# A change to a kernel

A Trainium2 kernel in Tile. Each change is traced through the code before it is run; then its result is given, and at the end why.

## The inputs

From the reference program:

~~~python
kernel_name = 'mk_conv_attn_hybrid_d2_conv_nchw96_99bd79'
~~~

The reference program's inputs, by name, type and shape:

~~~text
x: float32 [32, 96, 56, 56]
L0_conv_w1: float32 [576, 96]
L0_conv_g1: float32 [576]
L0_conv_b1: float32 [576]
L0_conv_m1: float32 [576]
L0_conv_v1: float32 [576]
L0_conv_wdw: float32 [576, 1, 3, 3]
L0_conv_gdw: float32 [576]
L0_conv_bdw: float32 [576]
L0_conv_mdw: float32 [576]
L0_conv_vdw: float32 [576]
L0_conv_w2: float32 [96, 576]
L0_conv_g2: float32 [96]
L0_conv_b2: float32 [96]
L0_conv_m2: float32 [96]
L0_conv_v2: float32 [96]
L1_attn_w1: float32 [192, 96]
L1_attn_bn1_gamma: float32 [192]
L1_attn_bn1_beta: float32 [192]
L1_attn_bn1_mean: float32 [192]
L1_attn_bn1_var: float32 [192]
L1_attn_r: float32 [192, 192]
L1_attn_i: float32 [192, 192]
L1_attn_rb: float32 [192]
L1_attn_ib: float32 [192]
L1_attn_w2: float32 [96, 192]
L1_attn_bn2_gamma: float32 [96]
L1_attn_bn2_beta: float32 [96]
L1_attn_bn2_mean: float32 [96]
L1_attn_bn2_var: float32 [96]
L1_ffn_W1: float32 [384, 96]
L1_ffn_b1: float32 [384]
L1_ffn_W2: float32 [96, 384]
L1_ffn_b2: float32 [96]
~~~

## The kernel

This version passes the check below. Parts that the changes do not touch are left out, as marked.

~~~python
import heapq
from contextlib import ExitStack
import numpy as np
import concourse.bass as bass
import concourse.tile as tile
from concourse import mybir
from concourse.masks import make_identity
from concourse._compat import with_exitstack
F32 = mybir.dt.float32
F16 = mybir.dt.float16
BF16 = mybir.dt.bfloat16
F8 = mybir.dt.float8e5
# ... lines 13 to 16 left out
C = 96
HD = 576
S = 56
NT = S * S
HA = 192
HF = 384
SK = 2 * S
NP = S // 2
R = 28
XR = R + 1
W = R * S
XW = XR * S
NK = 4
G = 7
RP = R // 2
EPS = 1e-5
KD = SK + 2
TAPS = [(0, 0)] + [(a, b) for a in (-1, 0, 1) for b in (-1, 0, 1) if (a, b) != (0, 0)]
def dft_constants():
# ... lines 36 to 43 left out
    wa = np.zeros((2, S, 2, 2, NP))
    for b in range(2):
        wa[b, :, b] = a1
    wb = np.zeros((2, S, NP, 2, S))
# ... lines 48 to 59 left out
    wb = wb.reshape(2, NP, 2, NP, 2, S).transpose(0, 2, 1, 3, 4, 5)
    q = t * S * np.outer(n, n)
    wc = np.zeros((2, S, 2, S))
    wc[0, :, 0], wc[1, :, 0] = np.cos(q), -np.sin(q)
    wc[0, :, 1], wc[1, :, 1] = np.sin(q), np.cos(q)
    ws = np.zeros((2, S, 2, S))
    ws[0, :NP, 0], ws[1, :NP, 0] = np.cos(p0).T, -np.sin(p0).T
    ws[1, 0, 0] = sign
# ... lines 68 to 97 left out
        self.take, self.give, self.late = take, give, late
        self.rank, self.at = rank, at
        self.left = len(after)
        self.next = []
        for a in after:
            a.next.append(self)
class Plan:
    LATE = {"PE": 0.23, "ACT": 0.18, "DVE": 0.15}
# ... lines 106 to 111 left out
    def step(self, engine, cost, emit, after=(), take=(), give=(), late=None, rank=None):
        late = self.LATE.get(engine, 0.1) if late is None else late
        if rank is None:
            rank = self.now
            self.now += self.pace
        s = Step(engine, cost, emit, list(after), list(take), list(give), late, rank, len(self.steps))
        self.steps.append(s)
        return s
    def emit(self):
        ready = {s.engine: [] for s in self.steps}
        idle = dict.fromkeys(ready, True)
        for s in self.steps:
            if not s.left:
                heapq.heappush(ready[s.engine], (s.rank, s.at, s))
        events, count, left = [(0.0, 0, None, None)], 1, len(self.steps)
        while events:
            now = events[0][0]
            while events and events[0][0] <= now:
                _, _, engine, s = heapq.heappop(events)
                if engine:
                    idle[engine] = True
                elif s:
                    for b in s.give:
                        self.free[b] += 1
                    for n in s.next:
                        n.left -= 1
                        if not n.left:
                            heapq.heappush(ready[n.engine], (n.rank, n.at, n))
            for engine, heap in ready.items():
# ... lines 141 to 143 left out
                while heap:
                    item = heapq.heappop(heap)
                    s = item[2]
                    short = {b for b in s.take if self.free[b] < s.take.count(b)}
                    if short or wanted.intersection(s.take):
                        wanted |= short
                        passed.append(item)
# ... lines 151 to 156 left out
                    heapq.heappush(events, (now + s.cost, count, engine, None))
                    heapq.heappush(events, (now + s.cost + s.late, count + 1, None, s))
                    count += 2
# ... lines 160 to 164 left out
def tile_kernel(ctx: ExitStack, tc: tile.TileContext, d: dict, out: bass.AP):
    nc = tc.nc
    nimg = d["x"].shape[0]
    x = d["x"].rearrange("i c a b -> i c (a b)")
    const = ctx.enter_context(tc.tile_pool(name="const", bufs=1))
    psa = ctx.enter_context(tc.tile_pool(name="psa", bufs=3, space=PSUM))
    psw = ctx.enter_context(tc.tile_pool(name="psw", bufs=1, space=PSUM))
    dram = ctx.enter_context(tc.tile_pool(name="scratch", bufs=2, space=DRAM))
    def psum():
        return psa.tile([128, 2, 512], F32, name="ps", tag="ps")
    def slots(ps):
        return ps.rearrange("p j (q w) -> p (j q) w", w=128)
    def cst(shape, name, dt=F32):
        return const.tile(shape, dt, name=name, tag=name)
    def newton(o, s, v, tmp):
        nc.vector.reciprocal(o, s)
# ... lines 181 to 227 stand in the diff
    b2q = cst([C, 1], "b2q")
    band = cst([128, 2, 3, 128], "band")
    gd = cst([KD, G, C], "gd")
# ... lines 231 to 309 stand in the diff
            nc.tensor.matmul(
                ps[0:1, 0, 0:C],
                lhsT=prb[0 : 128 - 64 * j, j : j + 1],
                rhs=w2a[0 : 128 - 64 * j, j, :],
# ... lines 314 to 352 stand in the diff
    HALVES = ((0, 4), (4, G))
    plan = Plan(
        {
            "ps": 3, "pw": 1, "hs": 3, "acc": 7, "product": 3, "hl0": 1, "hl1": 1, "al": 2,
            "xt": 1, "norma": 2, "brief": 3, "xnT": 1, "z": 2, "ya": 1, "wb": 1, "yb": 2,
            "V": 2, "eo": 3, "real": 1, "wd": 1, "gd": 1, "tt": 2, "normf": 2, "u8": 1, "uT": 1,
            "h8": 1, "h16": 2, "y16": 1, "ydr": 4, "gdr": 3, "tdr": 4,
        }
    )
    step = plan.step
    def pe(n, m, passes):
        return passes * max(0.838 * n, 0.872 * m) / 1000
    def act(n, columns=0, source=0.05):
        return source + 0.835 * n / 1000 + 0.093 * columns
    def dve(n, fixed=0.13):
# ... lines 368 to 373 stand in the diff
        def load():
            xs[img, s] = xs_ring[n % 3]
            at = base[s] * S
            nc.sync.dma_start(out=xs[img, s][0:C, :], in_=x[img, :, at : at + XW])
        after = []
        if n >= 3:
            i, t = divmod(n - 3, 2)
            after = [read[i, t], strips[i, t, "hl"]]
        loaded[img, s] = step("SP", 0.1, load, after, late=dma(C * XW), rank=16 * n - 24)
    def unit(img, s, k):
        n = (2 * img + s) * NK + k
# ... lines 385 to 387 left out
        def weight(dr, dc):
            at = 3 * (dr + 1) + dc + 1
            return wdw[:, k, at : at + 1]
        def expand(h):
            def mm():
                if h == 0:
                    u["hs"] = w2.tile([128, XR, S], F32, name="hs", bufs=3)
                u[h] = psum()
                for j in range(2):
                    at = (2 * h + j) * QW
                    nc.tensor.matmul(
                        u[h][:, j, 0:QW],
                        lhsT=w1T[:, 128 * k : 128 * (k + 1)],
                        rhs=xs[img, s][0:C, at : at + QW],
# ... lines 402 to 404 left out
            def evict():
                flat = u["hs"].rearrange("p r c -> p (r c)")
                nc.scalar.activation(
# ... lines 408 to 410 left out
                    bias=b1[:, k : k + 1],
                )
            after = [loaded[img, s]] if h == 0 else [u["first"]]
            e = u["first"] = step("PE", pe(QW, 128, 4), mm, after, ["ps"] + ["hs"] * (h == 0), rank=4 * n + OFF[0] + h)
            return step("ACT", act(2 * QW, 1), evict, [e], [], ["ps"], rank=4 * n + OFF[0] + h)
        e = [expand(0), expand(1)]
        def begin():
            acc[img, s, k] = w1.tile([128, R, S], F32, name="acc", bufs=7)
            nc.scalar.activation(
# ... lines 420 to 422 left out
                scale=weight(up, 0),
                bias=bd[:, k : k + 1],
            )
        def span(dr, dc):
            return max(0, -(o + dr)), min(R, XR - o - dr), max(0, -dc), S - max(0, dc)
        def product(dr):
            def f():
                ra, rb, _, _ = span(dr, 0)
                u["p", dr] = w1.tile([128, R, S], F32, name="product", bufs=3)
                nc.scalar.activation(
                    u["p", dr][:, ra:rb, :], u["hs"][:, ra + o + dr : rb + o + dr, :], AF.Copy, scale=weight(dr, 0)
                )
            return f
        def tap(dr, dc):
            def f():
                ra, rb, ca, cb = span(dr, dc)
                src = u["hs"][:, ra + o + dr : rb + o + dr, ca + dc : cb + dc]
                dst = acc[img, s, k][:, ra:rb, ca:cb]
                nc.vector.scalar_tensor_tensor(dst, src, weight(dr, dc), dst, ALU.mult, ALU.add)
            return f
        def add(to, dr):
            def f():
                ra, rb, _, _ = span(dr, 0)
                t = acc[img, s, k] if to is None else u["p", to]
                nc.gpsimd.dma_start(
                    out=t[:, ra:rb, :].rearrange("p r c -> p (r c)"),
                    in_=u["p", dr][:, ra:rb, :].rearrange("p r c -> p (r c)"),
                    accum_op=ALU.add,
                )
# ... lines 452 to 456 left out
        rest = [q for q in TAPS[1:] if q != (up, 0)]
# ... lines 458 to 460 left out
        for at, q in enumerate(rest):
# ... lines 462 to 466 left out
        ready[img, s, k] = step("ACT", act(W, 0, 0.09), finish, [t], rank=4 * n + OFF[3])
    def last_channels(img, s):
        plan.job(32 * img + 16 * s + START["last"], PACE["last"])
        u = {}
        H = hl[s]
        row = R * s - base[s]
        whole = slice(1 - s, RP + 1 - s)
        def expand():
            xv = xs[img, s].rearrange("p (r c) -> p r c", c=S)
            u["e"] = psum()
            def mm(i, j, at, n):
                a = row + at
                nc.tensor.matmul(
                    u["e"][64 * i : 64 * i + 64, j, (0 if n == 7 else 392) : (392 if n == 7 else 448)],
                    lhsT=w1T[:, NK * 128 :],
# ... lines 482 to 490 left out
            else:
                mm(0, 1, 2 * RP - 1, 1)
        def evict():
            bias = b1[:, NK : NK + 1]
            nc.scalar.activation(
                H[:, whole, :].rearrange("p (j r) c -> p j (r c)", j=2), u["e"][:, :, 0:392], AF.Relu, bias=bias
            )
            at = slice(64 - 64 * s, 128 - 64 * s)
            nc.scalar.activation(
                H[at, RP * s, :], u["e"][at, s, 392:448], AF.Relu, bias=bias[at, :]
            )
        e = step("PE", pe(392, 128, 4) + 0.12, expand, [loaded[img, s]], ["ps", f"hl{s}"])
        strips[img, s, "hl"] = e
        a = step("ACT", act(784, 1) + act(S, 1), evict, [e], [], ["ps"])
        def strip(o, j):
            def f():
                if o == j == 0:
                    acc[img, s, NK] = w1.tile([128, RP, S], F32, name="al", bufs=2)
                    u["d"] = psum()
                pv = u["d"][:, o, 0 : 7 * S].rearrange("p (r c) -> p r c", c=S)
                for dc in (0, -1, 1):
                    ca, cb = max(0, -dc), S - max(0, dc)
                    for t in range(2):
                        at, q = 64 * t, 7 * t + j
                        nc.tensor.matmul(
                            pv[at : at + 64, :, ca:cb],
                            lhsT=band[:, j, dc + 1, 64 * o : 64 * o + 64],
                            rhs=H[:, q : q + 7, ca + dc : cb + dc],
                            start=(j == 0 and dc == 0),
                            stop=(j == 1 and dc == 1),
                            skip_group_check=True,
                        )
            return f
        def finish():
            nc.scalar.activation(
                acc[img, s, NK].rearrange("p (r o) c -> p o r c", o=2),
                u["d"][:, :, 0 : 7 * S].rearrange("p o (r c) -> p o r c", c=S),
                AF.Relu,
                bias=bd[:, NK : NK + 1],
            )
        t = []
# ... lines 532 to 538 stand in the diff
            take = tokens.get("take", []) if n == 0 else []
            give = tokens.get("give", []) if n == len(steps) - 1 else []
            t = [step("DVE", 0.08, f, t, take, give, rank=plan.now)]
            plan.now += CHAIN * plan.pace
        return t
    def norm(u, tag, n, p, after, shift, give):
        stt = nc.vector.scalar_tensor_tensor
        def sums():
            u["st"] = w2.tile([p, n, 6], F32, name=f"st{tag}")
            u["w"], u["sd"], u["d"], u["r"], *m = (
                w2.tile([p, n], F32, name=f"{v}{tag}") for v in ("w", "sd", "d", "r") + ("m",) * shift
# ... lines 550 to 556 left out
        def both(name, at, op):
            return lambda: nc.vector.tensor_tensor(u[name], u["st"][:, :, at], u["st"][:, :, at + 3], op)
        def root():
            nc.scalar.activation(u["sd"], u["w"], AF.Sqrt, scale=1.0 / C)
        t = [step("DVE", 1.12, sums, after, [f"norm{tag}"])]
        if n > G:
            t.append(step("DVE", 1.12, more, t))
        first = [both("d", 1, ALU.subtract), both("w", 2, ALU.add)] + [both("m", 1, ALU.add)] * shift
        t = chain(t, first[:1]) + [s for f in first[1:] for s in chain(t, [f])]
        t = chain(
            t,
            [
                lambda: stt(u["d"], u["d"], C / 4.0, u["d"], ALU.mult, ALU.mult),
                lambda: stt(u["w"], u["d"], C * EPS, u["w"], ALU.add, ALU.add),
# ... lines 571 to 579 left out
        if shift:
            last.append(lambda: stt(u["m"], u["m"], -0.5, u["r"], ALU.mult, ALU.mult))
        return chain(t, last, give=give)
    sent, turns = {}, {}
    def front(img, s):
# ... lines 585 to 587 left out
        def conv(i):
            def f():
                if i == 0:
                    if s == 0:
                        ydr[img] = dram.tile([NP, SK, HA], F32, name="ydr", bufs=4)
                        tdr[img] = dram.tile([2, SK, RP * C], F32, name="tdr", bufs=4)
                    u["t"] = w1.tile([SK, RP, C], F32, name="xt")
                def add(n, t, src, rhs, rows=slice(None), **k):
                    nc.tensor.matmul(
                        u["pw"][0:SK, t, n % 4, 0:C],
                        lhsT=src[rows, (G * t + n) * SK : (G * t + n + 1) * SK],
# ... lines 599 to 602 left out
                if i % 4 == 0:
                    u["pw"] = psw.tile([128, 2, 4, 128], F32, name="pw", tag="pw")
                    n = min(4, G - i)
                    for t in range(2):
                        for m in range(i, i + n):
                            src = xs[img, s][:, x0 : x0 + W]
                            add(m, t, src, ident[0:C, 0:C], start=(m == i), stop=False, is_transpose=True)
                        nc.tensor.matmul(
                            u["pw"][0:SK, t, 0:n, 0:C],
                            lhsT=ones,
                            rhs=shb[:, 0:n, :],
# ... lines 614 to 617 left out
                for t in range(2):
                    for k in range(NK):
                        src = acc[img, s, k].rearrange("p r c -> p (r c)")
                        add(i, t, src, w2T[:, k, :], start=False, stop=False)
                if i in (3, 6):
                    last = acc[img, s, NK].rearrange("p r c -> p (r c)")
                    for n in range(i - i % 4, i + 1):
                        for t in range(2):
                            rows = slice(64 * t, 64 * t + 64)
                            nc.tensor.matmul(
                                u["pw"][0:SK, t, n % 4, 0:C],
                                lhsT=last[rows, n * SK : (n + 1) * SK],
                                rhs=w2T[rows, NK, :],
                                start=False,
                                stop=True,
                                skip_group_check=True,
                            )
            return f
        def evict(a, b):
            def f():
                nc.scalar.activation(
                    u["t"].rearrange("p (t i) c -> p t i c", t=2)[:, :, a:b, :],
                    u["pw"][0:SK, :, 0 : b - a, 0:C],
                    AF.Copy,
                )
# ... lines 643 to 649 stand in the diff
            cost = pe(C, SK, 16) + n * (pe(C, SK, 2) + 0.08)
            if i in (3, 6):
                cost += pe(C, SK, 2 * (i % 4 + 1))
            t = [
                step(
                    "PE",
                    cost,
                    conv(i),
                    t,
                    ["pw"] * (i % 4 == 0) + ["xt"] * (i == 0) + ["ydr", "tdr"] * (s == 0 and i == 0),
# ... lines 660 to 662 left out
            if i in (3, 6):
                a = i - i % 4
                ev.append(step("ACT", act((i + 1 - a) * 2 * C), evict(a, i + 1), t, [], ["pw"]))
        read[img, s] = t[0]
        sent[img, s] = step("SP", 0.1, keep, ev, late=dma(2 * SK * G * C) + 1)
        t = norm(u, "a", RP, SK, ev, False, [])
        for j in range(2):
            mixer_in(img, s, j, u, t)
    def mixer_in(img, s, j, v, after):
        h = 2 * s + j
        u = {}
        def scale():
# ... lines 675 to 681 stand in the diff
            for q in range(G):
                nc.tensor.transpose(pv[0:C, q, 0:SK], u["xn"][:, q, :], ident[0:SK, 0:SK])
        def turned():
            nc.scalar.activation(
                xnT[0:C, :].rearrange("p (q w) -> p q w", w=SK), slots(u["ps"])[0:C, 0:G, 0:SK], AF.Copy
            )
        t = step("PE", pe(SK, C, G), turn, [t], ["ps", "xnT"], ["brief"])
        t = step("ACT", act(G * SK), turned, [t], [], ["ps"])
        def project(i, a, b):
            def f():
                u["p", i] = psum()
                u["z", i] = w2.tile([SK, 4, HA], F32, name="z")
                pv = u["p", i].rearrange("p j (q w) -> p (j q) w", w=256)
                for q in range(a, b):
                    nc.tensor.matmul(
                        pv[0:SK, q - a, 0:HA],
                        lhsT=xnT[:, q * SK : (q + 1) * SK],
                        rhs=watt,
                        start=True,
                        stop=True,
                    )
            return f
        def bend(i, a, b):
            def f():
                pv = u["p", i].rearrange("p j (q w) -> p (j q) w", w=256)
                nc.scalar.activation(u["z", i][:, 0 : b - a, :], pv[0:SK, 0 : b - a, 0:HA], AF.Relu)
            return f
        def spread(i, a, b):
            def f():
                if i == 0:
                    u["ya"] = w1.tile([SK, G, HA], F32, name="ya")
                u["y", i] = psum()
                for j, q in enumerate(range(0, b - a, 2)):
                    e = min(q + 2, b - a)
                    nc.tensor.matmul(
                        u["y", i][0:SK, j, 0 : (e - q) * HA], lhsT=wa, rhs=u["z", i][:, q:e, :], start=True, stop=True
                    )
            return f
        def gather(i, a, b):
            def f():
                ps, ya = u["y", i], u["ya"]
                pv = ps[0:SK, :, 0 : 2 * HA].rearrange("p j (q h) -> p j q h", h=HA)
                if b - a == 4:
                    nc.scalar.activation(
                        ya[:, a:b, :].rearrange("p (j q) h -> p j (q h)", j=2), ps[0:SK, :, 0 : 2 * HA], AF.Copy
                    )
                else:
                    nc.scalar.activation(ya[:, a : a + 2, :], pv[:, 0, :, :], AF.Copy)
                    nc.scalar.activation(ya[:, a + 2 : b, :], pv[:, 1, 0 : b - a - 2, :], AF.Copy)
            return f
        ends = []
        for i, (a, b) in enumerate(HALVES):
            n = b - a
            p = step("PE", pe(HA, SK, 2 * n), project(i, a, b), [t], ["ps", "z"], ["xnT"] * i)
            p = step("ACT", act(n * HA), bend(i, a, b), [p], [], ["ps"])
            p = step("PE", pe(HA, SK, 2 * n), spread(i, a, b), [p] + ends, ["ps"] + ["ya"] * (i == 0), ["z"])
            ends = ends + [step("ACT", act(n * HA, 0, 0.05 + 0.05 * i), gather(i, a, b), [p], [], ["ps"])]
        def send():
            yv = ydr[img].rearrange("g (ri b p) h -> ri b g (p h)", ri=2, b=2)
            for b in range(2):
                for ri in range(2):
                    at = b * S + ri * NP
                    nc.sync.dma_start(
                        out=yv[ri, b, :, h * G * HA : (h + 1) * G * HA],
                        in_=u["ya"][at : at + NP, :, :].rearrange("p q h -> p (q h)"),
                    )
        sent[img, "y", h] = step("SP", 0.3, send, ends, [], ["ya"], late=dma(SK * G * HA))
    def mid(img, half):
        g0 = 2 * G * half
        plan.job(32 * img + START["mid"] + 16 * half, PACE["mid"])
        u = {}
        def matrix():
            u["wb"] = w1.tile([SK, 2 * G, SK], F32, name="wb")
            nc.sync.dma_start(
                out=u["wb"].rearrange("p k m -> p (k m)"), in_=d["wb"][:, g0 * SK : (g0 + 2 * G) * SK]
            )
        def load(t):
            def f():
                u["yb", t] = w2.tile([SK, G, HA], F32, name="yb")
                nc.sync.dma_start(
# ... lines 762 to 768 stand in the diff
            for t in range(2)
        ]
        def spread(part):
            def f():
                u["V", part] = w2.tile([128, G, 2, S], F32, name="V")
                u["eo", part] = w1.tile([128, G, 2, S], F32, name="eo", bufs=3)
                u["X", part] = psum()
                pv = slots(u["X", part])
                for q in range(G):
                    for s in range(2) if part == 2 else (part,):
                        if part == 2:
                            o, lhsT = pv[64 * s : 64 * s + 64, q, 0:SK], u["yb", s][:, q, 128:HA]
                        else:
                            o, lhsT = pv[:, q, 0:SK], u["yb", s][:, q, 0:128]
                        nc.tensor.matmul(o, lhsT=lhsT, rhs=u["wb"][:, G * s + q, :], start=True, stop=True)
            return f
        real = half == 0
        def weigh(part):
            def f():
                j = part // 2
                rd, im, rb, ib = (cw[:, j, n : n + 1] for n in range(4))
                V = u["V", part]
                Xv = slots(u["X", part])[:, 0:G, 0:SK].rearrange("p q (r w) -> p q r w", r=2)
                nc.scalar.activation(V[:, :, 0, :], Xv[:, :, 1, :], AF.Identity, scale=im, bias=rb)
                nc.scalar.activation(V[:, :, 1, :], Xv[:, :, 0, :], AF.Identity, scale=im, bias=ib)
                if real and part != 1:
                    u["real", part] = w1.tile([128, 2], F32, name=f"real{j}")
                    nc.scalar.activation(u["real", part], Xv[:, 0, :, 0], AF.Relu, scale=rd, bias=rb)
            return f
        def combine(part, op):
            def f():
                rd = cw[:, part // 2, 0:1]
                X = slots(u["X", part])[:, 0:G, 0:SK]
                V = u["V", part].rearrange("p q r w -> p q (r w)")
                to = V
                if op == ALU.subtract:
                    to = u["b", part] = w1.tile([128, G, SK], F32, name="sb", tag="brief", bufs=3)
                nc.vector.scalar_tensor_tensor(to, X, rd, V, ALU.mult, op)
            return f
        def bend(part):
            def f():
                nc.scalar.activation(u["V", part], u["V", part], AF.Relu)
            return f
        def fold(part):
            def f():
                j = part // 2
                a, e = u["V", part], u["eo", part]
                b = u["b", part].rearrange("p q (r w) -> p q r w", r=2)
                nc.vector.scalar_tensor_tensor(
                    e[:, :, 0, :], b[:, :, 0, :], m2rb[:, j : j + 1], a[:, :, 0, :], ALU.max, ALU.add
                )
                nc.vector.scalar_tensor_tensor(
                    e[:, :, 1, :], b[:, :, 1, :], 0.0, a[:, :, 1, :], ALU.min, ALU.add
                )
            return f
        def place(part):
            def f():
                n = 64 if part == 2 else 128
                nc.vector.tensor_copy(u["eo", part][0:n, 0, :, 0], u["real", part][0:n, :])
            return f
        folds = []
        for part in (0, 2, 1):
            r = real and part != 1
            need = [w] + (yb if part == 2 else [yb[part]])
# ... lines 833 to 861 left out
            def f():
                for q in range(G):
                    nc.tensor.matmul(
                        slots(u["P", t])[0:SK, q, 0:C],
                        lhsT=u["eo", t][:, q, :, :].rearrange("p r w -> p (r w)"),
                        rhs=w2a[:, 0, :],
                        start=False,
                        stop=True,
                        skip_group_check=True,
                    )
            return f
        def projected(t):
            def f():
                u["p", t] = w1.tile([SK, G * C], F32, name="pj", tag="brief", bufs=3)
                nc.scalar.activation(
                    u["p", t].rearrange("p (q c) -> p q c", c=C), slots(u["P", t])[0:SK, 0:G, 0:C], AF.Copy
                )
# ... lines 879 to 881 left out
            def f():
                p = u["p", t]
                ps = u["I", t] = psum()
                if half == 0 and t == 0:
                    nc.tensor.matmul(ps[0:SK, 0, 0:C], lhsT=ws, rhs=p[:, 0:C], start=True, stop=True)
                    nc.tensor.matmul(ps[0:SK, 0, C:n], lhsT=wc, rhs=p[:, C:n], start=True, stop=True)
                else:
                    nc.tensor.matmul(ps[0:SK, 0, 0:n], lhsT=wc, rhs=p[:, 0:n], start=True, stop=True)
                nc.tensor.matmul(ps[0:SK, 1, 0:n], lhsT=wc, rhs=p[:, n:], start=True, stop=True)
            return f
        def inverted(t):
            def f():
                if (img, "g") not in sent:
                    gdr[img] = dram.tile([NP, SK, C], F32, name="gdr", bufs=3)
                    sent[img, "g"] = True
                u["g", t] = w1.tile([SK, G * C], F32, name="gc", tag="brief", bufs=3)
                nc.scalar.activation(
                    u["g", t].rearrange("p (j w) -> p j w", j=2), u["I", t][0:SK, :, 0:n], AF.Copy
                )
            return f
        def send(t):
            def f():
                gv = gdr[img].rearrange("p (b ri g) c -> ri (p b) (g c)", b=2, ri=2)
                at = (g0 + G * t) * C
                for ri in range(2):
                    nc.sync.dma_start(out=gv[ri, :, at : at + G * C], in_=u["g", t][S * ri : S * (ri + 1), :])
# ... lines 908 to 918 left out
    def back(img, h):
# ... lines 920 to 925 left out
        def load():
            nc.sync.dma_start(
                out=gd[0:SK, :, :], in_=gdr[img][G * h : G * (h + 1)].rearrange("q p c -> p q c")
            )
# ... lines 930 to 932 left out
        after = [sent[img, "g", half, t] for half in range(2) for t in range(2)]
        loads = [
# ... lines 935 to 952 left out
        def quantize(a, b):
            def f():
                if a == 0:
                    u["u8"] = w1.tile([SK, G, C], F8, name="u8")
                for q in range(a, b):
                    nc.scalar.activation(
                        u["u8"][:, q, :],
                        u["t"][:, q, :],
                        AF.Identity,
                        scale=u["r"][:, q : q + 1],
                        bias=u["m"][:, q : q + 1],
                        saturate=False,
                    )
# ... lines 966 to 973 left out
        def turned():
            u["uT"] = w1.tile([C, G * SK], F8, name="uT")
            nc.scalar.activation(
# ... lines 977 to 979 left out
                saturate=False,
# ... lines 981 to 984 left out
            def f():
                if c == 0:
                    u["h8"] = w1.tile([128, 3, G * SK], F8, name="h8")
                u["h", c] = w2.tile([128, G * SK], F16, name="h16")
                u["H", c] = psum()
                for j in range(2):
                    nc.tensor.matmul(
                        u["H", c][:, j, 0:n],
                        lhsT=w1q[:, 128 * c : 128 * (c + 1)],
                        rhs=u["uT"][:, n * j : n * (j + 1)],
                        start=True,
                        stop=True,
                    )
            return f
        def copied(c):
            def f():
                nc.scalar.activation(u["h", c].rearrange("p (j w) -> p j w", j=2), u["H", c][:, :, 0:n], AF.Copy)
            return f
        def bend(c):
            def f():
                nc.vector.tensor_scalar(u["h", c], u["h", c], b1q[:, c : c + 1], 0.0, ALU.add, ALU.max)
            return f
        def quantized(c):
            def f():
                nc.scalar.activation(u["h8"][:, c, :], u["h", c], AF.Copy, saturate=False)
# ... lines 1010 to 1077 left out
def layouts(i):
# ... lines 1079 to 1084 left out
    bn = [hidden(i[p + n]) for n in ("g1", "b1", "m1", "v1", "gdw", "bdw", "mdw", "vdw")]
    cols = [i[p + n] for n in ("g2", "b2", "m2", "v2")]
    cols += [i[a + n] for n in ("bn2_gamma", "bn2_beta", "bn2_mean", "bn2_var")] + [i[f + "b2"]]
    wdw = np.asarray(i[p + "wdw"])[:, 0].swapaxes(1, 2).reshape(HD, 9)
    given = {
# ... lines 1090 to 1113 left out
def kernel(**inputs):
# ... lines 1115 to 1117 left out
    given = layouts(inputs)
# ... lines 1119 to 1130 left out
~~~

## The check

Each version is built for the chip and then run in the instruction-level simulator with its race detector on. The run must end, and the outputs must be finite and agree with the reference within bounds. A version can fail by a data race, a semaphore race, a deadlock, NaN or inf, wrong values, a read of memory that it has not written, or a refusal by the build. The simulator fills memory that was never written with NaN and refuses most reads of bytes that still belong to an earlier tile. Tile gives a tile its slot at its first write; tiles of one tag take their slots in the order in which the code first writes them, while other ready work may be reordered; a deadlock over slots is found when the kernel is built.

## Change 1, to the kernel above

~~~diff
--- before.py
+++ after.py
@@ -181,47 +181,25 @@
         nc.vector.tensor_mul(tmp, o, o)
         nc.vector.scalar_tensor_tensor(tmp, tmp, -0.5, v, ALU.mult, ALU.mult)
         nc.vector.scalar_tensor_tensor(o, tmp, 1.5, o, ALU.add, ALU.mult)
+    w2 = ctx.enter_context(tc.tile_pool(name="w2", bufs=2))
+    w1 = ctx.enter_context(tc.tile_pool(name="w1", bufs=1))
     ident = cst([128, 128], "ident")
-    make_identity(nc, ident)
     ident16 = cst([C, C], "ident16", F16)
-    nc.vector.tensor_copy(ident16, ident[0:C, 0:C])
     ident8 = cst([SK, SK], "ident8", F8)
-    nc.vector.tensor_copy(ident8, ident[0:SK, 0:SK], saturate=False)
-    def load(shape, name, src, dt=F32):
-        t = cst(shape, name, dt)
-        nc.sync.dma_start(out=t, in_=src)
-        return t
-    w1T = load([C, HD], "w1T", d["w1T"])
+    w1T = cst([C, HD], "w1T")
     w2T = cst([128, NK + 1, C], "w2T")
-    nc.sync.dma_start(
-        out=w2T[:, 0:NK, :], in_=d["w2T"][0 : NK * 128, :].rearrange("(k p) c -> p k c", p=128)
-    )
-    for s in range(2):
-        nc.sync.dma_start(out=w2T[64 * s : 64 * s + 64, NK, :], in_=d["w2T"][NK * 128 :, :])
-    wdw = load([128, NK + 1, 9], "wdw", d["wdw"])
+    wdw = cst([128, NK + 1, 9], "wdw")
     watt = cst([C + 1, HA], "watt")
-    nc.sync.dma_start(out=watt[0:C, :], in_=d["a_w1T"])
     w2a = cst([128, 2, C], "w2a")
-    nc.sync.dma_start(out=w2a[:, 0, :], in_=d["a_w2T"][0:128, :])
-    for s in range(2):
-        nc.sync.dma_start(out=w2a[64 * s : 64 * s + 64, 1, :], in_=d["a_w2T"][128:, :])
     cw = cst([128, 2, 4], "cw")
-    for n, v in enumerate((d["rd"], d["id"], d["bias"][0], d["bias"][1])):
-        v = v.rearrange("(p o) -> p o", o=1)
-        nc.sync.dma_start(out=cw[:, 0, n : n + 1], in_=v[0:128])
-        for s in range(2):
-            nc.sync.dma_start(out=cw[64 * s : 64 * s + 64, 1, n : n + 1], in_=v[128:])
-    wa = load([SK, SK], "wa", d["wa"])
-    wc = load([SK, SK], "wc", d["wc"])
-    ws = load([SK, SK], "ws", d["ws"])
+    wa = cst([SK, SK], "wa")
+    wc = cst([SK, SK], "wc")
+    ws = cst([SK, SK], "ws")
     b1 = cst([128, NK + 1], "b1")
     bd = cst([128, NK + 1], "bd")
     m2rb = cst([128, 2], "m2rb")
-    eps = cst([128, 1], "eps")
-    nc.vector.memset(eps, EPS)
     shb = cst([3, 4, C], "shb", BF16)
     ones = cst([3, SK], "ones", BF16)
-    nc.vector.memset(ones, 1.0)
     w1q = cst([C, HF], "w1q", F8)
     w2q = cst([128, 3, C], "w2q", F8)
     b1q = cst([128, 3], "b1q")
@@ -231,79 +209,138 @@
     xnT = cst([C + 1, G * SK], "xnT")
     xs_ring = [cst([C, XW], f"xs{j}") for j in range(3)]
     hl = [cst([128, RP + 1, S], f"hl{s}") for s in range(2)]
-    nc.vector.memset(hl[0][0:64, 0, :], 0.0)
-    nc.vector.memset(hl[1][64:128, RP, :], 0.0)
+    scratch = [w1.tile([128, G * SK], F32, name="eo", bufs=3) for _ in range(3)]
+    scratch += [w2.tile([128, G * SK], F32, name="V") for _ in range(2)]
+    scratch.append(w1.tile([SK, 2 * G * SK], F32, name="wb"))
+    scratch += [w2.tile([SK, G * HA], F32, name="yb") for _ in range(2)]
+    used = [0] * len(scratch)
+    def tmp(p, n, dt=F32):
+        words = n if dt == F32 else n // 2
+        t = next(j for j, v in reversed([*enumerate(scratch)]) if v.shape[0] >= p and used[j] + words <= v.shape[1])
+        v = scratch[t][0:p, used[t] : used[t] + words]
+        used[t] += words
+        return v if dt == F32 else v.bitcast(dt)
+    def load(queue, o, src):
+        queue.dma_start(out=o, in_=src)
+        return o
+    def row(queue, name, n, p):
+        return load(queue, tmp(p, n), d[name].partition_broadcast(p))
+    def column(queue, at):
+        with nc.allow_non_contiguous_dma(reason="96 numbers"):
+            return load(queue, tmp(1, C), d["cols"][:, at : at + 1].rearrange("c o -> o c"))
+    vec = load(nc.sync, tmp(128, 8 * (NK + 1)), d["bn"].rearrange("p v k -> p (v k)"))
+    vec = vec.rearrange("p (v k) -> p v k", v=8)
+    load(nc.sync, w1T, d["w1T"])
+    load(nc.sync, wdw, d["wdw"])
+    make_identity(nc, ident)
     nc.gpsimd.memset(xnT[C : C + 1, :], 1.0)
-    with tc.tile_pool(name="setup", bufs=1) as sp:
-        def row(name, n, p):
-            t = sp.tile([p, n], F32, name=f"row_{name}")
-            nc.sync.dma_start(out=t, in_=d[name].partition_broadcast(p))
-            return t
-        def column(at):
-            t = sp.tile([1, C], F32, name=f"col_{at}")
-            with nc.allow_non_contiguous_dma(reason="96 numbers"):
-                nc.sync.dma_start(out=t, in_=d["cols"][:, at : at + 1].rearrange("c o -> o c"))
-            return t
-        def scale_of(g, v, shape, name):
-            s = sp.tile(shape, F32, name=f"s_{name}")
-            tmp = sp.tile(shape, F32, name=f"t_{name}")
-            q = sp.tile(shape, F32, name=f"q_{name}")
-            nc.vector.tensor_scalar_add(v, v, EPS)
-            nc.scalar.activation(q, v, AF.Sqrt)
-            newton(s, q, v, tmp)
-            nc.vector.tensor_mul(s, s, g)
-            return s
-        def shift_of(o, b, m, s, shape, name):
-            tmp = sp.tile(shape, F32, name=f"h_{name}")
-            nc.vector.tensor_mul(tmp, m, s)
-            nc.vector.tensor_sub(o, b, tmp)
-        vec = sp.tile([128, 8, NK + 1], F32, name="vec")
-        nc.sync.dma_start(out=vec, in_=d["bn"])
-        shape = [128, NK + 1]
-        s = scale_of(vec[:, 4, :], vec[:, 7, :], shape, "d")
-        shift_of(bd, vec[:, 5, :], vec[:, 6, :], s, shape, "d")
-        nc.vector.tensor_mul(wdw, wdw, s.unsqueeze(2).to_broadcast([128, NK + 1, 9]))
-        s = scale_of(vec[:, 0, :], vec[:, 3, :], shape, "1")
-        shift_of(b1, vec[:, 1, :], vec[:, 2, :], s, shape, "1")
-        ps = psum()
-        for k in range(NK + 1):
-            j, at = divmod(128 * k, 512)
-            nc.tensor.matmul(
-                ps[0:C, j, at : at + 128],
-                lhsT=s[:, k : k + 1].to_broadcast([128, C]),
-                rhs=ident,
-                start=True,
-                stop=True,
-            )
-        nc.vector.tensor_mul(w1T[:, 0:512], w1T[:, 0:512], ps[0:C, 0, :])
-        nc.vector.tensor_mul(w1T[:, 512:HD], w1T[:, 512:HD], ps[0:C, 1, 0 : HD - 512])
-        s = scale_of(row("g2", C, 128), row("v2", C, 128), [128, C], "w2")
-        sh = sp.tile([1, C], F32, name="sh2")
-        shift_of(sh, column(1), column(2), s[0:1, :], [1, C], "w2")
+    nc.gpsimd.memset(band, 0.0)
+    nc.gpsimd.memset(hl[0][0:64, 0, :], 0.0)
+    nc.gpsimd.memset(hl[1][64:128, RP, :], 0.0)
+    nc.gpsimd.memset(ones, 1.0)
+    def loads():
+        q = nc.sync
+        rows = row(q, "g2", C, 128), row(q, "v2", C, 128), column(q, 1), column(q, 2)
+        load(q, w2T[:, 0:NK, :], d["w2T"][0 : NK * 128, :].rearrange("(k p) c -> p k c", p=128))
+        for s in range(2):
+            load(q, w2T[64 * s : 64 * s + 64, NK, :], d["w2T"][NK * 128 :, :])
+        yield rows
+        load(q, watt[0:C, :], d["a_w1T"])
+        rows = [row(q, n, HA, C + 1) for n in ("a_g1", "a_v1", "a_b1", "a_m1")]
+        load(q, wa, d["wa"])
+        yield rows
+        load(q, w2a[:, 0, :], d["a_w2T"][0:128, :])
+        for s in range(2):
+            load(q, w2a[64 * s : 64 * s + 64, 1, :], d["a_w2T"][128:, :])
+        for n, v in enumerate((d["rd"], d["id"], d["bias"][0], d["bias"][1])):
+            v = v.rearrange("(p o) -> p o", o=1)
+            load(q, cw[:, 0, n : n + 1], v[0:128])
+            for s in range(2):
+                load(q, cw[64 * s : 64 * s + 64, 1, n : n + 1], v[128:])
+        load(q, wc, d["wc"])
+        load(q, ws, d["ws"])
+        yield row(q, "a_g2", C, 128), row(q, "a_v2", C, 128), column(q, 5), column(q, 6)
+        f2 = tmp(128, 3 * C).rearrange("p (k c) -> p k c", k=3)
+        yield (
+            load(q, tmp(C, HF), d["f_W1T"]),
+            load(q, f2, d["f_W2T"].rearrange("(k p) c -> p k c", p=128)),
+            load(q, tmp(128, 3), d["f_b1"]),
+            load(q, tmp(C, 1), d["cols"][:, 8:9]),
+        )
+    given = []
+    loads = loads()
+    def fetch():
+        given.append(next(loads))
+    def scale_of(g, v, p, n):
+        s, r, w = tmp(p, n), tmp(p, n), tmp(p, n)
+        nc.vector.tensor_scalar_add(v, v, EPS)
+        nc.scalar.activation(r, v, AF.Sqrt)
+        newton(s, r, v, w)
+        nc.vector.tensor_mul(s, s, g)
+        return s
+    def shift_of(o, b, m, s, w):
+        nc.vector.tensor_mul(w, m, s)
+        nc.vector.tensor_sub(o, b, w)
+    s = scale_of(vec[:, 0, :], vec[:, 3, :], 128, NK + 1)
+    ps = psum()
+    for k in range(NK + 1):
+        j, at = divmod(128 * k, 512)
+        nc.tensor.matmul(
+            ps[0:C, j, at : at + 128],
+            lhsT=s[:, k : k + 1].to_broadcast([128, C]),
+            rhs=ident,
+            start=True,
+            stop=True,
+        )
+    shift_of(b1, vec[:, 1, :], vec[:, 2, :], s, tmp(128, NK + 1))
+    nc.vector.tensor_mul(w1T[:, 0:512], w1T[:, 0:512], ps[0:C, 0, :])
+    nc.vector.tensor_mul(w1T[:, 512:HD], w1T[:, 512:HD], ps[0:C, 1, 0 : HD - 512])
+    s = scale_of(vec[:, 4, :], vec[:, 7, :], 128, NK + 1)
+    shift_of(bd, vec[:, 5, :], vec[:, 6, :], s, tmp(128, NK + 1))
+    nc.vector.tensor_mul(wdw, wdw, s.unsqueeze(2).to_broadcast([128, NK + 1, 9]))
+    def bands(j):
+        def f():
+            for dc in range(3):
+                for i in range(2):
+                    for o in range(2):
+                        dr = 2 * j - 1 + i - o
+                        if abs(dr) <= 1:
+                            at, to = slice(64 * i, 64 * i + 64), slice(64 * o, 64 * o + 64)
+                            k = 3 * (dr + 1) + dc
+                            nc.vector.tensor_scalar_mul(band[at, j, dc, to], ident[at, at], wdw[at, NK, k : k + 1])
+        return f
+    def second():
+        g, v, b, m = given[0]
+        s = scale_of(g, v, 128, C)
+        sh, rest = tmp(1, C), tmp(1, C)
+        shift_of(sh, b, m, s[0:1, :], rest)
         for n in range(3):
-            part = sp.tile([1, 4, C], BF16, name=f"part{n}")
-            nc.vector.tensor_copy(part, sh.unsqueeze(1).to_broadcast([1, 4, C]))
-            nc.sync.dma_start(out=shb[n : n + 1, :, :], in_=part)
-            rest = sp.tile([1, C], F32, name=f"rest{n}")
-            nc.vector.tensor_sub(rest, sh, part[:, 0, :])
+            part = tmp(1, 4 * C, BF16)
+            nc.vector.tensor_copy(part.rearrange("p (q c) -> p q c", q=4), sh.unsqueeze(1).to_broadcast([1, 4, C]))
+            nc.scalar.dma_start(out=shb[n : n + 1, :, :].rearrange("p q c -> p (q c)"), in_=part)
+            nc.vector.tensor_sub(rest, sh, part[:, 0:C])
             sh = rest
         nc.vector.tensor_mul(w2T, w2T, s.unsqueeze(1).to_broadcast([128, NK + 1, C]))
-        s = scale_of(row("a_g2", C, 128), row("a_v2", C, 128), [128, C], "w2a")
-        sh = sp.tile([1, C], F32, name="sh2a")
-        shift_of(sh, column(5), column(6), s[0:1, :], [1, C], "w2a")
-        nc.vector.tensor_mul(w2a, w2a, s.unsqueeze(1).to_broadcast([128, 2, C]))
-        s1 = scale_of(row("a_g1", HA, C + 1), row("a_v1", HA, C + 1), [C + 1, HA], "watt")
+    def attention():
+        g, v, b, m = given[1]
+        s1 = scale_of(g, v, C + 1, HA)
         nc.vector.tensor_mul(watt[0:C, :], watt[0:C, :], s1[0:C, :])
-        mean = sp.tile([C, C], F32, name="mean")
+        mean = tmp(C, C)
         nc.vector.memset(mean, 1.0 / C)
         ps = psum()
         nc.tensor.matmul(ps[0:C, 0, 0:HA], lhsT=mean, rhs=watt[0:C, :], start=True, stop=True)
         nc.vector.tensor_sub(watt[0:C, :], watt[0:C, :], ps[0:C, 0, 0:HA])
-        sh1 = sp.tile([C + 1, HA], F32, name="sh1")
-        shift_of(sh1, row("a_b1", HA, C + 1), row("a_m1", HA, C + 1), s1, [C + 1, HA], "watt")
+        sh1 = tmp(C + 1, HA)
+        shift_of(sh1, b, m, s1, v)
         nc.vector.tensor_copy(watt[C : C + 1, :], sh1[C : C + 1, :])
+    def mixer():
+        g, v, b, m = given[2]
+        s = scale_of(g, v, 128, C)
+        sh = tmp(1, C)
+        shift_of(sh, b, m, s[0:1, :], tmp(1, C))
+        nc.vector.tensor_mul(w2a, w2a, s.unsqueeze(1).to_broadcast([128, 2, C]))
         nc.vector.tensor_scalar_mul(m2rb, cw[:, :, 2], -2.0)
-        prb = sp.tile([128, 2], F32, name="prb")
+        prb = tmp(128, 2)
         nc.vector.tensor_scalar_mul(prb, cw[:, :, 2], 2.0)
         ps = psum()
         for j in range(2):
@@ -314,39 +351,20 @@
                 start=(j == 0),
                 stop=(j == 1),
             )
-        ge = sp.tile([1, C], F32, name="ge")
-        nc.vector.tensor_copy(ge, ps[0:1, 0, 0:C])
-        for q in range(G):
-            nc.sync.dma_start(out=gd[SK : SK + 1, q, :], in_=sh)
-            nc.sync.dma_start(out=gd[SK + 1 : SK + 2, q, :], in_=ge)
-        nc.gpsimd.memset(band, 0.0)
-        for j in range(2):
-            for dc in range(3):
-                for i in range(2):
-                    for o in range(2):
-                        dr = 2 * j - 1 + i - o
-                        if abs(dr) <= 1:
-                            at, to = slice(64 * i, 64 * i + 64), slice(64 * o, 64 * o + 64)
-                            k = 3 * (dr + 1) + dc
-                            nc.vector.tensor_scalar_mul(band[at, j, dc, to], ident[at, at], wdw[at, NK, k : k + 1])
-        f1 = sp.tile([C, HF], F32, name="f1")
-        nc.sync.dma_start(out=f1, in_=d["f_W1T"])
+        for n, v in enumerate((sh, ps[0:1, 0, 0:C])):
+            rows = tmp(1, G * C)
+            nc.vector.tensor_copy(rows.rearrange("p (q c) -> p q c", q=G), v.unsqueeze(1).to_broadcast([1, G, C]))
+            nc.scalar.dma_start(out=gd[SK + n : SK + n + 1, :, :].rearrange("p q c -> p (q c)"), in_=rows)
+    def ffn():
+        f1, f2, fb, fc = given[3]
+        nc.vector.tensor_copy(ident16, ident[0:C, 0:C])
+        nc.vector.tensor_copy(ident8, ident[0:SK, 0:SK], saturate=False)
         nc.vector.tensor_copy(w1q, f1, saturate=False)
-        f2 = sp.tile([128, 3, C], F32, name="f2")
-        nc.sync.dma_start(out=f2, in_=d["f_W2T"].rearrange("(k p) c -> p k c", p=128))
         nc.vector.tensor_copy(w2q, f2, saturate=False)
-        fb = sp.tile([128, 3], F32, name="fb")
-        nc.sync.dma_start(out=fb, in_=d["f_b1"])
-        fb8 = sp.tile([128, 3], F8, name="fb8")
-        nc.vector.tensor_copy(fb8, fb, saturate=False)
-        nc.vector.tensor_copy(b1q, fb8)
-        fc = sp.tile([C, 1], F32, name="fc")
-        nc.sync.dma_start(out=fc, in_=d["cols"][:, 8:9])
-        fc8 = sp.tile([C, 1], F8, name="fc8")
-        nc.vector.tensor_copy(fc8, fc, saturate=False)
-        nc.vector.tensor_copy(b2q, fc8)
-    w2 = ctx.enter_context(tc.tile_pool(name="w2", bufs=2))
-    w1 = ctx.enter_context(tc.tile_pool(name="w1", bufs=1))
+        for o, v, p, n in ((b1q, fb, 128, 3), (b2q, fc, C, 1)):
+            v8 = tmp(p, 8, F8)[:, 0:n]
+            nc.vector.tensor_copy(v8, v, saturate=False)
+            nc.vector.tensor_copy(o, v8)
     xs, acc, ydr, gdr, tdr = {}, {}, {}, {}, {}
     base = [0, R - 1]
     QW = XW // 4
@@ -368,6 +386,12 @@
         return fixed + n / 960
     def dma(n):
         return 2.2 + n * 4 / 200e3
+    bands_set = [step("DVE", 1.2, bands(j), rank=2.0 + j) for j in range(2)]
+    sets = []
+    for n, (f, count) in enumerate(((second, 7), (attention, 6), (mixer, 21), (ffn, 4))):
+        t = step("SP", 0.55 * count, fetch, sets[-1:], late=4.0, rank=-20.0 + n)
+        sets.append(step("DVE", 3.0, f, sets[-1:] + [t], rank=14.0 + 4 * n))
+    second_set, mixer_set, *mid_set = sets
     loaded, ready, strips, read = {}, {}, {}, {}
     def load_half(img, s):
         n = 2 * img + s
@@ -532,7 +556,7 @@
         for o in range(2):
             for j in range(2):
                 first = ["ps", "al"] if o == j == 0 else []
-                t = [step("PE", pe(7 * S, 128, 6), strip(o, j), [a] + t, first, [f"hl{s}"] * (o * j))]
+                t = [step("PE", pe(7 * S, 128, 6), strip(o, j), [a] + t + bands_set, first, [f"hl{s}"] * (o * j))]
         strips[img, s] = step("ACT", act(14 * S, 1), finish, t, [], ["ps"])
     def chain(t, steps, **tokens):
         for n, f in enumerate(steps):
@@ -643,7 +667,7 @@
             return f
         def keep():
             nc.sync.dma_start(out=tdr[img][s], in_=u["t"].rearrange("p q c -> p (q c)"))
-        t = [ready[img, s, k] for k in range(NK)] + [strips[img, s]]
+        t = [ready[img, s, k] for k in range(NK)] + [strips[img, s], second_set]
         ev = []
         for i in range(G):
             n = min(4, G - i) if i % 4 == 0 else 0
@@ -675,7 +699,7 @@
             at = slice(G * j, G * j + G)
             u["xn"] = w1.tile([SK, G, C], F32, name="xn", tag="brief", bufs=3)
             nc.vector.tensor_mul(u["xn"], v["t"][:, at, :], v["r"][:, at].unsqueeze(2).to_broadcast([SK, G, C]))
-        t = step("DVE", dve(G * C, 0.06), scale, after + [sent[img, s]] * j, ["brief"], ["norma", "xt"] * j)
+        t = step("DVE", dve(G * C, 0.06), scale, after + [sent[img, s]] * j + [mixer_set], ["brief"], ["norma", "xt"] * j)
         def turn():
             u["ps"] = psum()
             pv = slots(u["ps"])
@@ -762,7 +786,7 @@
                     out=u["yb", t], in_=ydr[img][g0 + G * t : g0 + G * (t + 1)].rearrange("g p h -> p g h")
                 )
             return f
-        after = [sent[img, "y", h] for h in range(4)]
+        after = [sent[img, "y", h] for h in range(4)] + mid_set
         w = step("SP", 0.1, matrix, after[:1], ["wb"], late=dma(2 * G * SK * SK))
         yb = [
             step("SP", 0.1, load(t), after, ["yb"], ["ydr"] * (half and t), late=dma(SK * G * HA))
~~~

### Trace

1. Hunks in order.
- 181: pools w2 and w1 open first. Constants become bare `cst` tiles and `eps` goes. Fills of `ident16`, `ident8`, `w2T`, `watt`, `w2a`, `cw`, `wa`, `wc`, `ws` and `ones` move away.
- 231: pool "setup" is replaced by eight scratch tiles under tags eo, V, wb and yb, with a bump allocator `tmp`. Loads become a generator. `b1`, `bd`, `w1T` and `wdw` stay immediate; `bands`, `second`, `attention`, `mixer` and `ffn` are deferred.
- 314: `gd` rows and F8 casts go through `tmp`.
- 368: plan steps for the deferred functions.
- 532, 643, 675, 762: `bands_set`, `second_set`, `mixer_set` and `mid_set` are added to `after` lists.

2. Does the allocator run out? Tile indices are 0-2 eo (128x784), 3-4 V (128x784), 5 wb (112x1568) and 6-7 yb (112x1344). The search is reversed, so 128-partition requests start at index 4.
- Setup: vec 40, then 3*5+5 twice, gives V4 = 80.
- Fetch 0: two rows of 96, V4 = 272; two columns, yb7 = 192.
- `second`: 3*96, V4 = 560; sh and rest, yb7 = 384; three parts of 384 BF16 = 192 words, yb7 = 960.
- Fetch 1: four rows of 192 on 97 partitions. Two fill yb7 to exactly 1344, two give yb6 = 384.
- `attention`: 3*192, yb6 = 960; mean, 1056; sh1, 1248.
- Fetch 2: V4 = 752; column 5 fills yb6 to 1344; column 6 gives wb = 96.
- `mixer`: 3*96 does not fit V4, so V3 = 288; sh and its temporary, wb = 288; prb, V4 = 754; rows 672, wb = 960; the second 672 goes to eo2.
- Fetch 3: f2 288, V3 = 576; f_W1T 384, wb = 1344; f_b1, V4 = 757; column 8, wb = 1345.
- `ffn`: 8 F8 uses `n // 2` = 4 words, 16 bytes for 8 elements, enough. V4 = 761, wb = 1349.

Every request fits, and `next` never runs dry. eo0 and eo1 are never written, so they take no slot.

3. Do scratch shapes agree with later tiles of the tag? eo and V are 7*2*56 = 784; wb is 2*7*112 = 1568; yb is 7*192 = 1344. The bufs are 3, 2, 1 and 2 as before. No tag grows, and the setup pool is gone, so space does not rise.

4. Which step holds what? `second_set, mixer_set, *mid_set = sets` gives `second`, `attention` and [`mixer`, `ffn`]. The name `mixer_set` suggests `mixer`, but `mixer_in` needs `watt` and `wa`, which fetch 1 and `attention` write. That closes the naming question.

5. Is each constant written before the first emitted read? Tile orders by trace order, so emission order decides.
- `band`: the strip steps carry `bands_set`; the gpsimd memset is earlier.
- `w2T`, `shb`: conv's first step carries `second_set`, and `second` follows fetch 0.
- `ones`: memset immediately.
- `watt`, `wa`: `scale` carries `mixer_set`; project and spread follow it.
- `cw`, `m2rb`, `w2a`, `wc`, `ws`: the yb loads carry `mid_set`, and `need = [w] + ...yb` puts spread behind them.
- `gd` rows 112 and 113, `ident16`, `ident8`, `w1q`, `w2q`, `b1q`, `b2q`: back waits on `sent[img, "g", ...]`, produced by mid after `mid_set`.
- `eps`: the printed root uses `scale=1.0 / C` without it. Back's lines are partly left out.

6. Does `given[n]` exist when used? Fetch n depends on set n-1, and set n on fetch n, so four appends come in order. The generator yields four times.

7. Are arithmetic and aliasing preserved? `shift_of(sh, b, m, s[0:1, :], rest)` writes rest = m*s, then sh = b - rest. The loop computes rest = sh - part; the second trip is `rest = rest - part` at the same addresses, elementwise. The Trainium skill warns of partly overlapping operands; these coincide exactly. `shift_of(sh1, b, m, s1, v)` overwrites v after `scale_of` has finished with it. The second `tensor_copy` in `mixer` reads one PSUM operand with a zero step and writes fp32 SBUF, legal for VectorE. Two-input VectorE operands start at partition 0, except the `band` scalars, which share their quadrant. `rows` has 7*96 = 672 elements, matching one `gd` row. DMAs on scalar do not cast: BF16 to BF16, F32 to F32. GpSimd memsets touch only SBUF.

8. Can a real tile collide with a live scratch tile? For V, eo and yb, the new tiles are created in steps behind `mid_set`, after the last scratch access. For wb there is an exception: `w = step("SP", 0.1, matrix, after[:1], ["wb"], ...)`. The slice keeps only `sent[img, "y", 0]`, so `matrix` does not wait for `mid_set`.

9. Can `matrix` be emitted before the scratch wb is first written? That would be a cycle: column 6 would wait for the new wb, whose readers wait for yb, whose slot waits for `mixer`. The first scratch write is fetch 2, ready the moment `attention` completes, at rank -18 on SP. `sent[img, "y", 0]` must come after `scale`, itself behind `attention`, then turn, project, spread, gather and send with 5.2 of latency. Fetch 2 costs 11.55 on SP, so the send cannot even start ahead of it unless a chain of several engine steps fits into a 0.1 to 0.3 SP occupancy. Fetch 2 is emitted first, and scratch wb takes the slot.

10. Can `matrix` be emitted before `mixer`, fetch 3 or `ffn`? With T the end of `attention`, fetch 2 completes near T+15.6, `mixer` near T+18.6, `ffn` near T+28; `matrix` may be emitted from about T+17. So yes, possibly (START is left out). The new wb then waits for the scratch tile's release, which waits for f_W1T's load and the `ffn` casts. Those do not depend on `matrix`. The load is later in trace order on the same SP queue. The load writes a tile that already has its slot, so it goes ahead if SP may reorder. Then there is no cycle. It would be one only if SP were held strictly in trace order.

11. `attention` and `mixer` call `psum()` without the "ps" token, although psa has 3 bufs. Could a fourth tile wedge? It waits for one of the three slots. Live holders then are expand, strip, turn, project and spread tiles. Each is finished by its own PE work and an ACT eviction, none needing a later ps tile. Strip's `u["d"]` spans several PE steps; these have their slot, but may pass the blocked matmul only if PE may reorder. Mid's multi-step P tiles come after `mid_set`. This closes too, if the same reordering is allowed.

12. Names: `row` in `last_channels`, `loads` and `load` in `back`, and `load` in `load_half` are locals of their functions, so the closures keep the outer ones. `newton` takes `tmp` as a parameter, and `scale_of` passes `w`.

13. Weighing: no certain fault stands. The riskiest access is `matrix`'s new wb beside scratch wb, closed by fetch 2 being emitted first and, if SP may reorder, by ffn's independence of `matrix`. Second is the untokened PSUM tile. Either would show as a deadlock at build. Forecast: it passes, with deadlock the main remaining danger.

Verdict before the run: it passes the check (chance of passing: 70 in 100).

### Result

The version passed the check.

## Why change 1 passed

A near version read memory that it had not written, or went out of bounds:

~~~text
RuntimeError: Attempt to read data for sbuf tensor w2T_76 (id: 10) accessed memory that's uninitialized
~~~

From that version to this one:

~~~diff
--- before.py
+++ after.py
@@ -241,11 +241,13 @@
     def loads():
         q = nc.sync
-        yield row(q, "g2", C, 128), row(q, "v2", C, 128), column(q, 1), column(q, 2)
+        rows = row(q, "g2", C, 128), row(q, "v2", C, 128), column(q, 1), column(q, 2)
         load(q, w2T[:, 0:NK, :], d["w2T"][0 : NK * 128, :].rearrange("(k p) c -> p k c", p=128))
         for s in range(2):
             load(q, w2T[64 * s : 64 * s + 64, NK, :], d["w2T"][NK * 128 :, :])
+        yield rows
         load(q, watt[0:C, :], d["a_w1T"])
-        yield [row(q, n, HA, C + 1) for n in ("a_g1", "a_v1", "a_b1", "a_m1")]
+        rows = [row(q, n, HA, C + 1) for n in ("a_g1", "a_v1", "a_b1", "a_m1")]
         load(q, wa, d["wa"])
+        yield rows
         load(q, w2a[:, 0, :], d["a_w2T"][0:128, :])
         for s in range(2):
@@ -256,7 +258,7 @@
             for s in range(2):
                 load(q, cw[64 * s : 64 * s + 64, 1, n : n + 1], v[128:])
-        yield row(q, "a_g2", C, 128), row(q, "a_v2", C, 128), column(q, 5), column(q, 6)
         load(q, wc, d["wc"])
         load(q, ws, d["ws"])
+        yield row(q, "a_g2", C, 128), row(q, "a_v2", C, 128), column(q, 5), column(q, 6)
         f2 = tmp(128, 3 * C).rearrange("p (k c) -> p k c", k=3)
         yield (
@@ -387,5 +389,5 @@
     bands_set = [step("DVE", 1.2, bands(j), rank=2.0 + j) for j in range(2)]
     sets = []
-    for n, (f, count) in enumerate(((second, 4), (attention, 9), (mixer, 19), (ffn, 8))):
+    for n, (f, count) in enumerate(((second, 7), (attention, 6), (mixer, 21), (ffn, 4))):
         t = step("SP", 0.55 * count, fetch, sets[-1:], late=4.0, rank=-20.0 + n)
         sets.append(step("DVE", 3.0, f, sets[-1:] + [t], rank=14.0 + 4 * n))
~~~

The place most easily broken is a constant whose load runs inside a generator. `fetch` runs `loads` only as far as the next `yield`, so a load after a `yield` is emitted by the next fetch. That fetch waits for the previous set through `sets[-1:]`.

`second` ends with `nc.vector.tensor_mul(w2T, w2T, ...)`, which reads all of `w2T`. In the near version the first `yield` stood before the three `w2T` loads, so fetch 0 did not issue them. Fetch 1 did, after `second`, so the multiply read memory that nothing had written. The message names `w2T_76`. It does not name the reading instruction, but `second` certainly reads `w2T` before the load on every schedule.

Here the rows are kept in `rows`, the three loads follow, and `yield rows` comes last. Fetch 0 therefore writes `w2T` before `second`, and `second_set` in `t = [ready[img, s, k] for k in range(NK)] + [strips[img, s], second_set]` holds conv behind both.

The same hunk moves the `wa` load ahead of the second `yield`, where `mixer_set` covers it. With the load left in fetch 2, no dependency would hold the `spread` of `mixer_in` behind it; only ranks and costs, as in step 9, would put it first (not run alone).

The deciding rule comes from the code's generator order and the check's refusal of unwritten memory.

On a chip. No chip run of this version is shown, and a pass in the simulator leaves that open.

The trace in hindsight. The forecast was right. Step 5 decided it, but thinly: "`second` follows fetch 0" does not place the `w2T` loads ahead of the first `yield`, which is exactly what the near version lacked. Step 6 counted the four yields, not what each contains.

Step 10's "`mixer` near T+18.6" holds as a rounding that leaves out the 0.15 of DVE latency: fetch 2 gives 11.55 + 4.0 = 15.55, and 3.0 + 0.15 more gives 18.70. Nothing turns on the difference. The allocator sums of step 2 recount correctly.

Steps 10 and 11 rested on assumed reordering, and step 10 also on the left-out START values. The pass settles that neither the `wb` slot nor the untokened `psum()` calls deadlock in this build.

To carry over. When constant loads move into a generator consumed one `yield` at a time, check for each deferred function that every tensor it reads is loaded before the `yield` its own fetch stops at, and that each later reader waits for that fetch.
